# A change to a kernel

A Trainium2 kernel in Tile for eight cores. Each change is traced through the code before it is run; then its result is given, and at the end why.

## The inputs

From the reference program:

~~~python
kernel_name = 'mk_conv_seq_d2_conv_nchw96_r4_8a7427'
~~~

The reference program's inputs, by name, type and shape, before any split over the cores:

~~~text
x: bfloat16 [32, 24, 56, 56]
L0_conv_conv_w: bfloat16 [24, 1, 7, 7]
L0_conv_conv_b: bfloat16 [24]
L0_conv_ln_g: bfloat16 [24]
L0_conv_ln_b: bfloat16 [24]
L0_conv_w1: bfloat16 [24, 96]
L0_conv_b1: bfloat16 [96]
L0_conv_w2: bfloat16 [96, 24]
L0_conv_b2: bfloat16 [24]
L0_conv_layer_scale: bfloat16 [24, 1, 1]
L1_conv_fc1_w: bfloat16 [24, 24]
L1_conv_fc1_b: bfloat16 [24]
L1_conv_fc1_s: bfloat16 [24]
L1_conv_fc1_t: bfloat16 [24]
L1_conv_ew: bfloat16 [48, 48]
L1_conv_eb: bfloat16 [48]
L1_conv_es: bfloat16 [48]
L1_conv_et: bfloat16 [48]
L1_conv_fc2_w: bfloat16 [24, 48]
L1_conv_fc2_b: bfloat16 [24]
L1_conv_fc2_s: bfloat16 [24]
L1_conv_fc2_t: bfloat16 [24]
~~~

## The kernel

This version passes the check below.

~~~python
import contextlib
import ml_dtypes
import numpy as np
import concourse.bass as bass
from concourse import mybir
BF = mybir.dt.bfloat16
F16 = mybir.dt.float16
F32 = mybir.dt.float32
ACT = mybir.ActivationFunctionType
OP = mybir.AluOpType
EN = mybir.EngineType
AX = mybir.AxisListType
PSUM = bass.MemoryType.PSUM
BIG = 30000.0
NPOS = 7
CH = 448
NT = 7
def input_shard_spec():
    return {"x": (("core_a", "core_b", "hbm"), None, None, None)}
def _tables():
    p = np.arange(128)
    ident = np.eye(128, dtype=np.float32)
    neg = np.zeros((128, 64), np.float32)
    neg[p, p % 64] = -BIG
    tri = np.zeros((128, 128), np.float32)
    same = (p[:, None] // 64) == (p[None, :] // 64)
    tri[(p[:, None] <= p[None, :]) & same] = 1.0
    tri += 64.0 * ident
    rep = np.zeros((128, 128), np.float32)
    for b in range(4):
        for c in range(24):
            rep[c, 32 * b + c] = 1.0
    flip = np.zeros((128, 128), np.float32)
    for hf in range(2):
        for m in range(56):
            flip[64 * hf + m, 64 * hf + 55 - m] = 1.0
    cb = np.concatenate([ident, rep, flip, tri, neg], axis=1)
    blk = np.zeros((128, 4), np.float32)
    live = p % 32 < 24
    blk[p[live], p[live] // 32] = 1.0
    pad = np.zeros((128, 2), np.float32)
    pad[p % 32 == 24, 0] = 1.0
    pad[(p % 32 == 24) | (p % 32 == 25), 1] = 1.0
    cf = np.concatenate([ident, blk, pad], axis=1)
    return cb, cf
def kernel(tc, ins, outs):
    nc = tc.nc
    out = outs[0]
    cb_np, cf_np = _tables()
    cb_d = nc.inline_tensor(cb_np.astype(ml_dtypes.bfloat16), name="cbt")
    cf_d = nc.inline_tensor(cf_np.astype(np.float32), name="cft")
    zr_d = nc.inline_tensor(np.zeros((25, 400), ml_dtypes.bfloat16), name="zrt")
    q_d = nc.dram_tensor("qflat", (25 * 448,), BF)
    x = ins["x"]
    with contextlib.ExitStack() as es_:
        const = es_.enter_context(tc.tile_pool(name="const", bufs=1))
        lnst = contextlib.ExitStack()
        ln = lnst.enter_context(tc.tile_pool(name="ln", bufs=1))
        mst = es_.enter_context(tc.manual_schedule(engines={EN.PE, EN.Activation, EN.DVE, EN.Pool, EN.SP}))
        nc.sync.dma_start(out=bass.AP(q_d, 399, [[448, 24], [1, 49]]),
                          in_=ins["L0_conv_conv_w"][:, :, :, :].rearrange("c o a b -> c (o a b)"))
        nc.scalar.dma_start(out=bass.AP(q_d, 0, [[448, 25], [1, 399]]), in_=zr_d[:, 0:399])
        nc.scalar.dma_start(out=bass.AP(q_d, 11151, [[49, 1], [1, 49]]), in_=zr_d[0:1, 0:49])
        xs = ln.tile([128, 12, 4, 62], BF, name="xs")
        xsf = xs[:].rearrange("p c b w -> p (c b) w")
        nc.vector.memset(xsf[:, :, 0:3], 0.0)
        nc.vector.memset(xsf[:, :, 59:62], 0.0)
        ones = const.tile([128, 128], BF, name="ones")
        nc.vector.memset(ones[:], 1.0)
        ones1 = ones[0:1, :]
        T = ln.tile([128, 12 * 448], BF, name="T")
        for b in range(4):
            for cg in range(2):
                eng = nc.sync if cg == 0 else nc.scalar
                eng.dma_start(out=xs[64 * cg : 64 * cg + 56, :, b, 3:59],
                              in_=x[b, 12 * cg : 12 * cg + 12, :, :].rearrange("c h w -> h c w"))
        for cg in range(2):
            nc.gpsimd.dma_start(out=xs[64 * cg + 56 : 64 * cg + 64, :, :, 3:59],
                                in_=bass.AP(zr_d, 0, [[0, 8], [56, 48], [1, 56]]))
        for g in range(3):
            nc.sync.dma_start(out=T[:, g * 1792 : g * 1792 + 1736], in_=bass.AP(q_d, 35 + g * 1792, [[5376, 2], [7, 64], [1, 1736]]))
        cbias = const.tile([1, 24], BF, name="cbias")
        nc.gpsimd.dma_start(out=cbias[:], in_=ins["L0_conv_conv_b"][:].unsqueeze(0))
        cb = const.tile([128, 576], BF, name="cb")
        ident = cb[:, 0:128]
        rep = cb[:, 128:256]
        flip = cb[:, 256:384]
        tri = cb[:, 384:512]
        negI = cb[:, 512:576].unsqueeze(1).broadcast_to([128, 7, 64])
        vn = const.tile([24, 10], BF, name="vn")
        names = ["L0_conv_ln_g", "L0_conv_ln_b", "L1_conv_fc1_s", "L1_conv_fc1_b", "L1_conv_fc1_t",
                 "L1_conv_fc2_s", "L1_conv_fc2_b", "L1_conv_fc2_t", "L0_conv_layer_scale", "L0_conv_b2"]
        def load_v(i, eng):
            a = ins[names[i]]
            a = a[:, :, :].rearrange("c a b -> c (a b)") if names[i] == "L0_conv_layer_scale" else a[:].unsqueeze(1)
            eng.dma_start(out=vn[:, i : i + 1], in_=a)
        w1n = const.tile([25, 96], BF, name="w1n")
        w2n = const.tile([96, 24], BF, name="w2n")
        fc1n = const.tile([24, 24], BF, name="fc1n")
        cf = const.tile([128, 134], F32, name="cf")
        identf = cf[:, 0:128]
        blk4 = cf[:, 128:132]
        pad1 = cf[:, 132:133]
        pad2 = cf[:, 133:134]
        for i in (8, 9, 0, 1, 2, 3, 4, 5, 6, 7):
            load_v(i, nc.gpsimd)
        nc.scalar.dma_start(out=w2n[:], in_=ins["L0_conv_w2"][:, :])
        nc.scalar.dma_start(out=fc1n[:], in_=ins["L1_conv_fc1_w"][:, :])
        nc.scalar.dma_start(out=w1n[0:24, :], in_=ins["L0_conv_w1"][:, :])
        nc.scalar.dma_start(out=w1n[24:25, :], in_=ins["L0_conv_b1"][:].unsqueeze(0))
        nc.sync.dma_start(out=cb[:], in_=cb_d[:, :])
        nc.sync.dma_start(out=cf[:], in_=cf_d[:, :])
        xc = const.tile([128, 3136], BF, name="xc")
        nc.vector.memset(xc[:], 0.0)
        for b in range(4):
            nc.sync.dma_start(out=xc[32 * b : 32 * b + 24, :], in_=x[b, :, :, :].rearrange("c h w -> c (h w)"))
        ewn = const.tile([48, 48], BF, name="ewn")
        nc.sync.dma_start(out=ewn[:], in_=ins["L1_conv_ew"][:, :])
        fc2n = const.tile([24, 48], BF, name="fc2n")
        nc.sync.dma_start(out=fc2n[:], in_=ins["L1_conv_fc2_w"][:, :])
        on = const.tile([48, 3], BF, name="on")
        for i, n in enumerate(["L1_conv_eb", "L1_conv_es", "L1_conv_et"]):
            nc.sync.dma_start(out=on[:, i : i + 1], in_=ins[n][:].unsqueeze(1))
        zT = const.tile([128, 2, 14, 2, 56], F16, name="zT")
        epsv = const.tile([128, 1], F32, name="epsv")
        nc.vector.memset(epsv[:], 1e-5)
        def ztile(name, shape, dt, dst=None):
            t_ = const.tile(shape, dt, name=name)
            nc.gpsimd.memset(t_[:], 0.0)
            return t_
        halfm = const.tile([128, 16], F32, name="halfm")
        nc.gpsimd.memset(halfm[:], -0.5)
        w1p = ztile("w1p", [128, 4, 96], BF)
        rep25 = ztile("rep25", [25, 4, 32], BF)
        f1r = ztile("f1r", [24, 4, 32], BF)
        f1bd = ztile("f1bd", [128, 128], BF)
        f1T = ztile("f1T", [24, 4, 32], F32)
        er = ztile("er", [48, 3, 32], BF)
        WA = ztile("WA", [128, 2, 64], BF)
        WS = ztile("WS", [128, 2, 64], BF)
        WB = ztile("WB", [128, 2, 48], BF)
        f2r = ztile("f2r", [24, 128], BF)
        fc2p = ztile("fc2p", [112, 2, 128], BF)
        z = ln.tile([128, 2, 56, 32], F16, name="z")
        nc.gpsimd.memset(z[:, :, :, 24:32], 0.0)
        identh = const.tile([128, 128], F16, name="identh")
        nc.gpsimd.tensor_copy(out=identh[:], in_=flip)
        nc.gpsimd.tensor_copy(out=rep25[:, :, 0:25], in_=ident[0:25, 0:25].unsqueeze(1).broadcast_to([25, 4, 25]))
        nc.gpsimd.tensor_copy(out=f1r[:, :, 0:24], in_=fc1n[:].unsqueeze(1).broadcast_to([24, 4, 24]))
        V = const.tile([128, 10], F32, name="V")
        lng, lnb, f1s, f1b, f1t, f2s, f2b, f2t, lsv, b2v = [V[:, i : i + 1] for i in range(10)]
        lnbp = const.tile([128, 1], F32, name="lnbp")
        w2Tl = const.tile([24, 96], F32, name="w2Tl")
        F2h = const.tile([96, 24], F16, name="F2h")
        F2l = const.tile([96, 24], BF, name="F2l")
        vb = const.tile([128, 1], F32, name="vb")
        ybias = const.tile([128, 1], F32, name="ybias")
        obias = const.tile([128, 1], F32, name="obias")
        w2l = const.tile([96, 24], BF, name="w2l")
        def acopy(o, i, **kw):
            nc.scalar.activation(out=o, in_=i, func=ACT.Copy, **kw)
        def prep_v(pw):
            nc.tensor.matmul(pw[:, 0:10], lhsT=rep[0:24, :], rhs=vn[:], start=True, stop=True)
            nc.vector.tensor_copy(out=V[:], in_=pw[:, 0:10])
            nc.vector.tensor_tensor(out=lnbp[:], in0=lnb, in1=pad1, op=OP.add)
            nc.vector.tensor_tensor(out=vb[:], in0=lsv, in1=b2v, op=OP.mult)
        def prep_w1(pw):
            nc.tensor.matmul(pw[:, 0:96], lhsT=rep25[:].rearrange("p a b -> p (a b)"), rhs=w1n[:], start=True, stop=True)
            for b in range(4):
                acopy(w1p[32 * b : 32 * b + 32, b, :], pw[32 * b : 32 * b + 32, 0:96])
        def prep_w2(pw):
            nc.tensor.matmul(pw[0:24, 0:96], lhsT=w2n[:], rhs=ident[0:96, 0:96], start=True, stop=True)
            nc.scalar.activation(out=w2Tl[:], in_=pw[0:24, 0:96], func=ACT.Identity, scale=lsv[0:24, :])
        def prep_fc1(pw):
            nc.tensor.matmul(pw[:, 0:24], lhsT=f1r[:].rearrange("p a b -> p (a b)"), rhs=ident[0:24, 0:24], start=True, stop=True)
            for b in range(4):
                acopy(f1bd[32 * b : 32 * b + 32, 32 * b : 32 * b + 24], pw[32 * b : 32 * b + 32, 0:24])
            acopy(f1T[:, :, 0:24], pw[0:24, 0:24].unsqueeze(1).broadcast_to([24, 4, 24]))
        def prep_F2(pw):
            nc.tensor.matmul(pw[0:96, 0:24], lhsT=w2Tl[:], rhs=f1T[:, 0, 0:24], start=True, stop=True)
            nc.vector.tensor_copy(out=F2h[:], in_=pw[0:96, 0:24])
            nc.vector.tensor_tensor(out=F2l[:], in0=pw[0:96, 0:24], in1=F2h[:], op=OP.subtract)
        def prep_yb(pw):
            nc.tensor.matmul(pw[:, 0:1], lhsT=f1T[:].rearrange("p a b -> p (a b)"), rhs=vb[0:24, :], start=True, stop=True)
            nc.vector.tensor_tensor(out=ybias[:], in0=pw[:, 0:1], in1=f1b, op=OP.add)
            nc.vector.tensor_scalar(out=ybias[:], in0=ybias[:], scalar1=f1s, scalar2=f1t, op0=OP.mult, op1=OP.add)
            nc.vector.tensor_tensor(out=ybias[:], in0=ybias[:], in1=pad2, op=OP.add)
        with tc.tile_pool(name="ps1", bufs=1, space=PSUM) as ps1, \
             tc.tile_pool(name="psw", bufs=1, space=PSUM) as psw, \
             lnst:
            cps = [ps1.tile([128, 512], F32, name=f"cp{k}") for k in range(6)]
            stat = psw.tile([128, 512], F32, name="stat", tag="st")
            pw = psw.tile([128, 512], F32, name="pw", tag="pw")
            def warm(n):
                for _ in range(n):
                    nc.tensor.matmul(pw[:].rearrange("p (a b) -> p a b", a=4), lhsT=ones[:], rhs=ones[:].unsqueeze(1).broadcast_to([128, 4, 128]),
                                     start=True, stop=True)
            warm(26)
            sq0 = const.tile([1, 1], F32, name="sq0")
            nc.scalar.activation(out=sq0[:], in_=ones[0:1, 0:1], func=ACT.Sqrt)
            psum_ = ln.tile([128, 6, 112], F32, name="psum_")
            sq = ln.tile([128, 6, 4, 112], BF, name="sq")
            def conv(i, hooks={}):
                for cg in range(2):
                    nc.tensor.matmul(cps[2 * i + cg][:, 0:448], lhsT=ones1,
                                     rhs=cbias[:, 12 * cg + 4 * i : 12 * cg + 4 * i + 4].unsqueeze(2).broadcast_to([1, 4, 112]),
                                     start=True, stop=False, skip_group_check=True)
                for c4 in range(4):
                    c = 4 * i + c4
                    for dx in range(7):
                        for cg in range(2):
                            r0 = 64 * cg
                            for hf in range(2):
                                nc.tensor.matmul(
                                    cps[2 * i + cg][64 * hf : 64 * hf + 56, c4 * 112 : c4 * 112 + 112].rearrange("p (a b) -> p a b", a=2),
                                    lhsT=T[r0 : r0 + 64, c * 448 : c * 448 + 392].rearrange("p (m d) -> p d m", d=7)[:, dx, :],
                                    rhs=xs[r0 : r0 + 64, c, hf::2, dx : dx + 56],
                                    start=False, stop=(dx == 6 and c4 == 3), skip_group_check=True,
                                    tile_position=(r0, 64 * hf))
                    for f in hooks.get(c4, ()):
                        f()
                for cg in range(2):
                    bk = 2 * i + cg
                    nc.vector.tensor_reduce(out=psum_[:, bk, :], in_=cps[bk][:, 0:448].rearrange("p (c n) -> p n c", c=4), axis=AX.X, op=OP.add)
                    if bk:
                        nc.vector.tensor_tensor(out=psum_[:, 0, :], in0=psum_[:, 0, :], in1=psum_[:, bk, :], op=OP.add)
            svar = (stat[:, 128:184], pw[:, 128:184])
            def center(bk, ip):
                sl = slice(56 * ip, 56 * ip + 56)
                ob = cps[bk][:, 0:448].rearrange("p (c n) -> p c n", c=4)[:, :, sl]
                nc.tensor.matmul(ob, lhsT=ident, rhs=mh[:, sl].unsqueeze(1).broadcast_to([128, 4, 56]), start=False, stop=False, skip_group_check=True)
                nc.tensor.matmul(ob, lhsT=ident, rhs=ml[:, sl].unsqueeze(1).broadcast_to([128, 4, 56]), start=False, stop=True, skip_group_check=True)
                nc.scalar.activation(out=sq[:, bk, :, sl], in_=ob, func=ACT.Square)
            def squares(bk, ip):
                for c4 in range(4):
                    nc.tensor.matmul(svar[ip], lhsT=ident, rhs=sq[:, bk, c4, 56 * ip : 56 * ip + 56], start=(bk == 0 and c4 == 0),
                                     stop=(bk == 5 and c4 == 3), skip_group_check=True)
            def rstd(ip):
                nc.scalar.activation(out=rs[:, 56 * ip : 56 * ip + 56], in_=svar[ip], func=ACT.Sqrt, bias=epsv[:], scale=1.0 / 24)
            def scale(ip):
                r = rs[:, 56 * ip : 56 * ip + 56]
                nc.vector.reciprocal(out=r, in_=r)
                for bk in range(6):
                    c0 = 12 * (bk % 2) + 4 * (bk // 2)
                    nc.vector.tensor_tensor(
                        out=z[:, ip, :, c0 : c0 + 4].rearrange("p n c -> p c n"),
                        in0=cps[bk][:, 0:448].rearrange("p (c n) -> p c n", c=4)[:, :, 56 * ip : 56 * ip + 56],
                        in1=r.unsqueeze(1).broadcast_to([128, 4, 56]), op=OP.mult)
            def P(f):
                return lambda: f(pw)
            conv(0)
            conv(1, {3: [P(prep_v)]})
            conv(2, {0: [P(prep_w2)], 2: [P(prep_fc1)], 3: [P(prep_w1)]})
            warm(7)
            mh = ln.tile([128, 112], BF, name="mh")
            ml = ln.tile([128, 112], BF, name="ml")
            rs = ln.tile([128, 112], F32, name="rs")
            nc.vector.tensor_scalar(out=mh[:], in0=psum_[:, 0, :], scalar1=-1.0 / 24, scalar2=None, op0=OP.mult)
            nc.vector.scalar_tensor_tensor(out=ml[:], in0=psum_[:, 0, :], scalar=-1.0 / 24, in1=mh[:], op0=OP.mult, op1=OP.subtract)
            for bk in range(6):
                center(bk, 0)
                if bk:
                    squares(bk - 1, 0)
            center(0, 1)
            squares(5, 0)
            center(1, 1)
            squares(0, 1)
            rstd(0)
            scale(0)
            for bk in range(2, 6):
                center(bk, 1)
                squares(bk - 1, 1)
            squares(5, 1)
            rstd(1)
            nc.scalar.activation(out=sq0[:], in_=rs[0:1, 56:57], func=ACT.Gelu)
            scale(1)
            for ip in range(2):
                for wq in range(4):
                    n = 4 if wq < 3 else 2
                    pz = psw.tile([128, 4, 128], F32, name="pz", tag=("st", "pw")[wq % 2])
                    for k in range(n):
                        wb = wq * 4 + k
                        nc.tensor.matmul(pz[:, k, :], lhsT=z[:, ip, 4 * wb : 4 * wb + 4, :].rearrange("p a b -> p (a b)"),
                                         rhs=identh[:], start=True, stop=True)
                    zo = zT[:, ip, wq * 4 : wq * 4 + n]
                    zi = pz[:, 0:n, :].rearrange("p k (f h) -> p k f h", f=2)[:, :, :, 0:56]
                    if ip == 0 or wq % 2 == 0:
                        nc.scalar.activation(out=zo, in_=zi, func=ACT.Identity, scale=lng, bias=lnbp[:])
                    else:
                        nc.vector.tensor_scalar(out=zo, in0=zi, scalar1=lng, scalar2=lnbp[:], op0=OP.mult, op1=OP.add)
        on32 = const.tile([48, 4], F32, name="on32")
        dw = const.tile([48, 24], F32, name="dw")
        er4 = const.tile([48, 3, 4, 32], BF, name="er4")
        def prep_edges():
            nc.vector.tensor_copy(out=on32[:, 0:3], in_=on[:])
            esv = on32[:, 1:2]
            nc.vector.tensor_scalar(out=on32[:, 3:4], in0=on32[:, 0:1], scalar1=esv, scalar2=on32[:, 2:3], op0=OP.mult, op1=OP.add)
            nc.vector.tensor_tensor(out=dw[:], in0=ewn[:, 0:24], in1=ewn[:, 24:48], op=OP.subtract)
            nc.vector.tensor_scalar(out=er[:, 0, 0:24], in0=dw[:], scalar1=esv, scalar2=None, op0=OP.mult)
            nc.vector.tensor_scalar(out=er[:, 1, 0:24], in0=ewn[:, 24:48], scalar1=esv, scalar2=None, op0=OP.mult)
            nc.vector.tensor_scalar(out=er[:, 2, 0:24], in0=ewn[:, 0:24], scalar1=esv, scalar2=None, op0=OP.mult)
            nc.vector.tensor_copy(out=er[:, 0, 24:25], in_=on32[:, 3:4])
            nc.vector.tensor_tensor(out=er[:, 0, 25:26], in0=on32[:, 3:4], in1=er[:, 0, 24:25], op=OP.subtract)
            nc.vector.tensor_copy(out=er[:, 2, 24:26], in_=er[:, 0, 24:26])
            nc.vector.tensor_copy(out=er4[:], in_=er[:].unsqueeze(2).broadcast_to([48, 3, 4, 32]))
            pe = psm.tile([128, 3, 48], F32, name="pe", tag="sm")
            for kd in range(3):
                nc.tensor.matmul(pe[:, kd, :], lhsT=er4[:, kd].rearrange("p a b -> p (a b)"), rhs=ident[0:48, 0:48], start=True, stop=True)
            for kd, W in ((1, WB), (0, WA), (2, WS)):
                for b in range(4):
                    sl = slice(32 * b, 32 * b + 32)
                    nc.vector.tensor_copy(out=W[sl, b % 2, 0:48], in_=pe[sl, kd, :])
        def prep_out():
            for j in range(2):
                nc.vector.tensor_scalar(out=f2r[:, 64 * j : 64 * j + 48], in0=fc2n[:], scalar1=f2s[0:24, :], scalar2=None, op0=OP.mult)
            pf2 = psm.tile([112, 24], F32, name="pf2", tag="sm")
            nc.tensor.matmul(pf2[:], lhsT=f2r[:, 0:112], rhs=ident[0:24, 0:24], start=True, stop=True)
            for j in range(2):
                for u in range(2):
                    b = 2 * (j ^ u) + u
                    nc.vector.tensor_copy(out=fc2p[64 * j : 64 * j + 48, u, 32 * b : 32 * b + 24], in_=pf2[64 * j : 64 * j + 48, :])
            pl = psm.tile([96, 24], F32, name="pl", tag="sm")
            nc.tensor.matmul(pl[:], lhsT=w2Tl[:], rhs=identf[0:24, 0:24], start=True, stop=True)
            nc.vector.tensor_copy(out=w2l[:], in_=pl[:])
            nc.vector.tensor_scalar(out=obias[:], in0=f2s, scalar1=f2b, scalar2=f2t, op0=OP.mult, op1=OP.add)
            nc.vector.tensor_tensor(out=obias[:], in0=obias[:], in1=vb[:], op=OP.add)
        psm = es_.enter_context(tc.tile_pool(name="psm", bufs=4, space=PSUM, reuse_waits="tile"))
        psg = es_.enter_context(tc.tile_pool(name="psg", bufs=2, space=PSUM, reuse_waits="tile"))
        wk = es_.enter_context(tc.tile_pool(name="wk", bufs=2, reuse_waits="tile"))
        rcv = const.tile([128, 8, NT, CH], BF, name="rcv")
        ov = out[:, :, :, :].rearrange("(r b) c h w -> b c r (h w)", b=4)
        cc = es_.enter_context(tc.collective(replica_groups=[list(range(8))], shared_outs=[rcv[:]], sems=NT))
        offs = [0, 128, 256, 320]
        st = [dict() for _ in range(NT)]
        def wt(t, name, shape, dt, bufs=2):
            st[t][name] = wk.tile(shape, dt, name=name, bufs=bufs)
            return st[t][name]
        def hidden(t, b):
            h0 = 8 * t
            if b == 0:
                wt(t, "g", [96, 4, CH], F16, 7)
            g = st[t]["g"]
            hf, ip = b % 2, b // 2
            ph = psm.tile([96, CH], F32, name="ph", tag="sm")
            pv4 = ph[:].rearrange("p (s r k) -> p s r k", s=7, r=8)
            for wp in range(4):
                nc.tensor.matmul(pv4[:, :, :, wp::4].rearrange("p s r k -> p s k r"), lhsT=w1p[:, wp, :],
                                 rhs=zT[:, ip, :, hf, h0 : h0 + 8], start=True, stop=True, skip_group_check=True)
            nc.scalar.activation(out=g[:, b, :], in_=ph[:], func=ACT.Gelu)
        def ystage(t):
            h0 = 8 * t
            g = st[t]["g"]
            py = psm.tile([128, CH], F32, name="py", tag="sm")
            xv = xc[:, h0 * 56 : h0 * 56 + CH].rearrange("p (r s k) -> p s r k", r=8, s=7)
            nc.tensor.matmul(py[:], lhsT=f1bd[:], rhs=xv, start=True, stop=False, skip_group_check=True)
            for W in (F2h, F2l):
                for b in range(4):
                    nc.tensor.matmul(py[32 * b : 32 * b + 24, :], lhsT=W[:], rhs=g[:, b, :], start=False, stop=(W is F2l),
                                     skip_group_check=True, tile_position=(0, 32 * b))
            y32 = wt(t, "y32", [128, CH], F32, 6)
            nc.scalar.activation(out=y32[:], in_=py[:], func=ACT.Identity, scale=f1s, bias=ybias[:])
            ysq = wt(t, "ysq", [128, CH], F32)
            (nc.vector if t == 0 else nc.gpsimd).tensor_tensor(out=ysq[:], in0=y32[:], in1=y32[:], op=OP.mult)
            ybf = wt(t, "ybf", [128, CH], BF, 7)
            nc.gpsimd.tensor_copy(out=ybf[:], in_=y32[:])
        def norms(t):
            ysq = st[t]["ysq"]
            pn = psm.tile([128, 4, 4], F32, name="pn", tag="sm")
            for k in range(4):
                nc.tensor.matmul(pn[:, k, :], lhsT=ysq[:, offs[k] : offs[k] + 128], rhs=blk4, start=True, stop=True)
            n2 = wt(t, "n2", [128, 16], F32)
            nc.vector.tensor_scalar(out=n2[:], in0=pn[:].rearrange("p a b -> p (a b)"), scalar1=1e-24, scalar2=None, op0=OP.max)
        def rsq(t):
            rn = wt(t, "rn", [128, 16], F32)
            nc.gpsimd.tensor_tensor(out=rn[:], in0=st[t]["n2"][:], in1=halfm[:], op=OP.pow)
            rh = wt(t, "rh", [128, 16], BF, 7)
            nc.gpsimd.tensor_copy(out=rh[:], in_=rn[:])
            rl = wt(t, "rl", [128, 16], BF, 7)
            nc.gpsimd.tensor_tensor(out=rl[:], in0=rn[:], in1=rh[:], op=OP.subtract)
        def normed(t):
            pr = psm.tile([128, CH], F32, name="pr", tag="sm")
            for k in range(4):
                for r in (st[t]["rh"], st[t]["rl"]):
                    for b in range(4):
                        nc.tensor.matmul(pr[32 * b : 32 * b + 32, offs[k] : offs[k] + 128],
                                         lhsT=r[:, 4 * k + b : 4 * k + b + 1].broadcast_to([128, 32]), rhs=ident,
                                         start=(r is st[t]["rh"]), stop=(r is st[t]["rl"]), skip_group_check=True, tile_position=(0, 32 * b))
            xn = wt(t, "xn", [128, CH], F16)
            nc.vector.tensor_tensor(out=xn[:], in0=st[t]["y32"][:], in1=pr[:], op=OP.mult)
        def simil(t):
            xn = st[t]["xn"]
            S = [psm.tile([128, CH], F32, name=f"S{v}", tag="sm") for v in range(2)]
            for v in range(2):
                nc.tensor.matmul(S[v][:].rearrange("p (s j) -> p s j", s=NPOS), lhsT=ident, rhs=negI, start=True, stop=False, skip_group_check=True)
            for p in range(NPOS):
                for b in range(4):
                    v, u = b // 2, b % 2
                    a = xn[32 * b : 32 * b + 24, p * 64 : p * 64 + 64]
                    nc.tensor.matmul(S[v][64 * u : 64 * u + 64, p * 64 : p * 64 + 64], lhsT=a, rhs=a,
                                     start=False, stop=(p == NPOS - 1), skip_group_check=True, tile_position=(32 * b, 64 * u))
            st[t]["S"] = S
        def topk(t):
            S = st[t]["S"]
            m8 = wt(t, "m8", [128, 2, NPOS, 8], F32)
            mask = wt(t, "mask", [128, NPOS, 2, 64], BF)
            for v in range(2):
                for p in range(NPOS):
                    nc.vector.max(out=m8[:, v, p, :], in_=S[v][:, p * 64 : p * 64 + 64])
                nc.vector.tensor_tensor(out=mask[:, :, v, :], in0=S[v][:].rearrange("p (s j) -> p s j", s=NPOS),
                                        in1=m8[:, v, :, 7:8].broadcast_to([128, NPOS, 64]), op=OP.is_ge)
        def masksT(t, h):
            mask = st[t]["mask"]
            if h == 0:
                wt(t, "mTs", [128, 896], BF)
            lo_, n = 4 * h, (4 if h == 0 else 3)
            mT = psm.tile([128, n * 128], F32, name="mT", tag="sm")
            for k in range(n):
                nc.tensor.matmul(mT[:, k * 128 : k * 128 + 128], lhsT=mask[:, lo_ + k].rearrange("p a b -> p (a b)"), rhs=ident,
                                 start=True, stop=True, skip_group_check=True)
            nc.scalar.activation(out=st[t]["mTs"][:, lo_ * 128 : (lo_ + n) * 128], in_=mT[:], func=ACT.Copy)
        def ranks(t, h):
            if h == 0:
                wt(t, "rank", [128, 896], BF)
            lo_, n = 512 * h, (512 if h == 0 else 384)
            pR = psm.tile([128, n], F32, name="pR", tag="sm")
            nc.tensor.matmul(pR[:], lhsT=tri, rhs=st[t]["mTs"][:, lo_ : lo_ + n], start=True, stop=True)
            nc.scalar.activation(out=st[t]["rank"][:, lo_ : lo_ + n], in_=pR[:], func=ACT.Copy)
        def onehot(t, parts=((0, 896),)):
            OH = wt(t, "OH", [128, 8, 896], BF)
            for c0, c1 in parts:
                for k in range(8):
                    nc.vector.tensor_scalar(out=OH[:, k, c0:c1], in0=st[t]["rank"][:, c0:c1], scalar1=65.0 + k, scalar2=None, op0=OP.is_equal)
        def nodesB(t, h):
            ybf = st[t]["ybf"]
            if h == 0:
                wt(t, "Bs", [128, NPOS, 2, 48], BF)
            lo_, n = 4 * h, (4 if h == 0 else 3)
            pB = psm.tile([128, n, 96], F32, name="pB", tag="sm")
            for k in range(n):
                p = lo_ + k
                for v in range(2):
                    nc.tensor.matmul(pB[64 * v : 64 * v + 64, k, :], lhsT=ybf[64 * v : 64 * v + 64, p * 64 : p * 64 + 64],
                                     rhs=WB[64 * v : 64 * v + 64].rearrange("p a b -> p (a b)"),
                                     start=True, stop=True, skip_group_check=True, tile_position=(64 * v, 64 * v))
            nc.scalar.activation(out=st[t]["Bs"][:, lo_ : lo_ + n].rearrange("p k u o -> p (k u o)"),
                                 in_=pB[:].rearrange("p k o -> p (k o)"), func=ACT.Copy)
        def gather(t, p):
            if p == 0:
                wt(t, "H", [112, 9, 2, CH], BF)
            ybf, Bs, OH, H = st[t]["ybf"], st[t]["Bs"], st[t]["OH"], st[t]["H"]
            G = psg.tile([128, 2, 512], F32, name="G")
            for b in range(4):
                v, u = b // 2, b % 2
                j = v ^ u
                yb = ybf[64 * v : 64 * v + 64, p * 64 : p * 64 + 64].unsqueeze(1).broadcast_to([64, 8, 64])
                nc.tensor.matmul(G[64 * j : 64 * j + 64, u, :], lhsT=WA[64 * v : 64 * v + 64, u, :], rhs=yb, start=True, stop=False,
                                 skip_group_check=True, tile_position=(64 * v, 64 * j))
            for b in range(4):
                v, u = b // 2, b % 2
                j = v ^ u
                oh = OH[64 * v : 64 * v + 64, :, p * 128 + u * 64 : p * 128 + u * 64 + 64]
                nc.tensor.matmul(G[64 * j : 64 * j + 48, u, :], lhsT=Bs[64 * v : 64 * v + 64, p, u, :], rhs=oh, start=False, stop=True,
                                 skip_group_check=True, tile_position=(64 * v, 64 * j))
            nc.scalar.activation(out=H[:, 0:8, :, p * 64 : p * 64 + 64].rearrange("p k u i -> p u k i"),
                                 in_=G[0:112].rearrange("p u (k i) -> p u k i", k=8), func=ACT.Gelu)
        def selfterm(t):
            ybf, H = st[t]["ybf"], st[t]["H"]
            G = psg.tile([128, 2, 512], F32, name="G")
            for b in range(4):
                v, u = b // 2, b % 2
                j = v ^ u
                nc.tensor.matmul(G[64 * j : 64 * j + 64, u, 0:CH], lhsT=WS[64 * v : 64 * v + 64, u, :], rhs=ybf[64 * v : 64 * v + 64, :],
                                 start=True, stop=True, skip_group_check=True, tile_position=(64 * v, 64 * j))
            nc.scalar.activation(out=H[:, 8, :, :], in_=G[0:112, :, 0:CH], func=ACT.Gelu)
        def tree0(t):
            Hf = st[t]["H"][:].rearrange("p k w n -> p k (w n)")
            M4 = wt(t, "M4", [112, 4, 896], BF, 1)
            nc.vector.tensor_tensor(out=M4[:], in0=Hf[:, 0:4], in1=Hf[:, 4:8], op=OP.max)
        def tree(t):
            M4 = st[t]["M4"]
            Hf = st[t]["H"][:].rearrange("p k w n -> p k (w n)")
            nc.vector.tensor_tensor(out=M4[:, 0:2], in0=M4[:, 0:2], in1=M4[:, 2:4], op=OP.max)
            nc.vector.tensor_tensor(out=M4[:, 0], in0=M4[:, 0], in1=M4[:, 1], op=OP.max)
            HM = wt(t, "HM", [112, 2, CH], BF)
            nc.vector.tensor_tensor(out=HM[:].rearrange("p w n -> p (w n)"), in0=M4[:, 0], in1=Hf[:, 8], op=OP.max)
        def final(t):
            h0 = 8 * t
            HM, g = st[t]["HM"], st[t]["g"]
            pf = psm.tile([128, CH], F32, name="pf", tag="sm")
            pfn = pf[:].rearrange("p (r s k) -> p s r k", r=8, s=7)
            for u in range(2):
                nc.tensor.matmul(pfn, lhsT=fc2p[:, u, :], rhs=HM[:, u, :], start=(u == 0), stop=False, skip_group_check=True)
            for b in range(4):
                nc.tensor.matmul(pfn[32 * b : 32 * b + 24], lhsT=w2l[:], rhs=g[:, b, :], start=False, stop=False,
                                 skip_group_check=True, tile_position=(0, 32 * b))
            nc.tensor.matmul(pf[:], lhsT=ident, rhs=xc[:, h0 * 56 : h0 * 56 + CH], start=False, stop=True, skip_group_check=True)
            ot = wt(t, "ot", [128, CH], BF)
            nc.scalar.activation(out=ot[:], in_=pf[:], func=ACT.Identity, bias=obias[:])
        def send(t):
            h0 = 8 * t
            inc = cc.remote_dma_broadcast_einops(rcv[:, :, t, :], st[t]["ot"][:], remote_sem=cc.sems[t], repeat="R p f -> S p R f")
            cc.wait_inc(cc.sems[t], inc, acquire=[rcv[:, :, t, :]])
            for b in range(4):
                nc.sync.dma_start(out=ov[b, :, :, h0 * 56 : h0 * 56 + CH], in_=rcv[32 * b : 32 * b + 24, :, t, :])
        def ok(t):
            return 0 <= t < NT
        def hid(t, bs=range(4)):
            for b in bs:
                hidden(t, b)
        def two(f, t):
            f(t, 0)
            f(t, 1)
        hid(0, (0, 1))
        for f in (prep_F2, prep_yb):
            f(psm.tile([128, 128], F32, name="pp", tag="sm"))
        hid(0, (2, 3))
        ystage(0)
        hid(1, (0, 1))
        norms(0)
        rsq(0)
        hid(1, (2, 3))
        ystage(1)
        prep_edges()
        hid(2)
        ystage(2)
        normed(0)
        simil(0)
        topk(0)
        norms(1)
        rsq(1)
        two(nodesB, 0)
        hid(3)
        two(masksT, 0)
        norms(2)
        two(ranks, 0)
        onehot(0, ((0, 512), (512, 896)))
        rsq(2)
        ystage(3)
        normed(1)
        prep_out()
        simil(1)
        for i in range(NT + 1):
            a, x_, b_, c, d = i + 4, i + 2, i + 1, i, i - 1
            if ok(c):
                gather(c, 0)
            if ok(b_):
                topk(b_)
            if ok(a):
                hid(a, (0, 1))
            if ok(c):
                gather(c, 1)
            if ok(a):
                hid(a, (2, 3))
            if ok(x_):
                normed(x_)
            if ok(c):
                gather(c, 2)
            if ok(a):
                ystage(a)
            if ok(d):
                tree0(d)
                tree(d)
            if ok(b_):
                two(masksT, b_)
            if ok(c):
                gather(c, 3)
            if ok(b_):
                two(ranks, b_)
            if ok(a - 1) and a - 1 >= 3:
                norms(a - 1)
                rsq(a - 1)
            if ok(c):
                gather(c, 4)
            if ok(b_):
                two(nodesB, b_)
                onehot(b_)
            if ok(d):
                final(d)
                send(d)
            if ok(c):
                gather(c, 5)
            if ok(x_):
                simil(x_)
            if ok(c):
                gather(c, 6)
                selfterm(c)
~~~

## The check

Each version is built for the chip and then run in the instruction-level simulator with its race detector on. The run must end, and the outputs must be finite and agree with the reference within bounds. A version can fail by a data race, a semaphore race, a deadlock, NaN or inf, wrong values, a read of memory that it has not written, or a refusal by the build. The simulator fills memory that was never written with NaN and refuses most reads of bytes that still belong to an earlier tile. Tile gives a tile its slot at its first write; tiles of one tag take their slots in the order in which the code first writes them, while other ready work may be reordered; a deadlock over slots is found when the kernel is built. The race detector takes semaphore waits and drains, with what follows from them, as order. Queue order serves between TensorE's matmuls and transposes, except in the row-tile case below; on another engine it does not order a compute instruction's write after an earlier compute instruction's read, whatever the distance. It also counts as data races, when nothing orders them, two engines on one PSUM bank and 32-partition quadrant, reads included; two matmuls from different row tiles of one tiling mode into one bank and quadrant; and two Pool instructions in which different Q7 cores both read or both write the same 16 partitions, the cores being counted from each operand's start partition. A wait on an engine's compute instruction covers its earlier compute instructions. Most reads of SBUF or PSUM bytes last written under another tensor's name are refused, padding included.

## Change 1, to the kernel above

~~~diff
--- before.py
+++ after.py
@@ -57,10 +57,13 @@
         lnst = contextlib.ExitStack()
         ln = lnst.enter_context(tc.tile_pool(name="ln", bufs=1))
         mst = es_.enter_context(tc.manual_schedule(engines={EN.PE, EN.Activation, EN.DVE, EN.Pool, EN.SP}))
-        nc.sync.dma_start(out=bass.AP(q_d, 399, [[448, 24], [1, 49]]),
-                          in_=ins["L0_conv_conv_w"][:, :, :, :].rearrange("c o a b -> c (o a b)"))
-        nc.scalar.dma_start(out=bass.AP(q_d, 0, [[448, 25], [1, 399]]), in_=zr_d[:, 0:399])
-        nc.scalar.dma_start(out=bass.AP(q_d, 11151, [[49, 1], [1, 49]]), in_=zr_d[0:1, 0:49])
+        cw = ln.tile([24, 49], BF, name="cw")
+        nc.sync.dma_start(out=cw[:], in_=ins["L0_conv_conv_w"][:, :, :, :].rearrange("c o a b -> c (o a b)"))
+        nc.scalar.dma_start(out=bass.AP(q_d, 0, [[10809, 2], [1, 57]]), in_=zr_d[0:2, 0:57])
+        qt = ln.tile([24, 7, 64], BF, name="qt")
+        nc.vector.memset(qt[:], 0.0)
+        nc.vector.tensor_copy(out=qt[:, :, 0:7], in_=cw[:].rearrange("c (a b) -> c b a", a=7))
+        nc.sync.dma_start(out=bass.AP(q_d, 57, [[448, 24], [1, 448]]), in_=qt[:].rearrange("c a b -> c (a b)"))
         xs = ln.tile([128, 12, 4, 62], BF, name="xs")
         xsf = xs[:].rearrange("p c b w -> p (c b) w")
         nc.vector.memset(xsf[:, :, 0:3], 0.0)
@@ -78,7 +81,7 @@
             nc.gpsimd.dma_start(out=xs[64 * cg + 56 : 64 * cg + 64, :, :, 3:59],
                                 in_=bass.AP(zr_d, 0, [[0, 8], [56, 48], [1, 56]]))
         for g in range(3):
-            nc.sync.dma_start(out=T[:, g * 1792 : g * 1792 + 1736], in_=bass.AP(q_d, 35 + g * 1792, [[5376, 2], [7, 64], [1, 1736]]))
+            nc.sync.dma_start(out=T[:, g * 1792 : g * 1792 + 1784], in_=bass.AP(q_d, 5 + g * 1792, [[5376, 2], [1, 64], [1, 1784]]))
         cbias = const.tile([1, 24], BF, name="cbias")
         nc.gpsimd.dma_start(out=cbias[:], in_=ins["L0_conv_conv_b"][:].unsqueeze(0))
         cb = const.tile([128, 576], BF, name="cb")
@@ -188,7 +191,7 @@
         with tc.tile_pool(name="ps1", bufs=1, space=PSUM) as ps1, \
              tc.tile_pool(name="psw", bufs=1, space=PSUM) as psw, \
              lnst:
-            cps = [ps1.tile([128, 512], F32, name=f"cp{k}") for k in range(6)]
+            cps = [ps1.tile([128, 512], F32, name=f"cp{k}", tag=f"cp{k}") for k in range(6)]
             stat = psw.tile([128, 512], F32, name="stat", tag="st")
             pw = psw.tile([128, 512], F32, name="pw", tag="pw")
             def warm(n):
@@ -213,7 +216,7 @@
                             for hf in range(2):
                                 nc.tensor.matmul(
                                     cps[2 * i + cg][64 * hf : 64 * hf + 56, c4 * 112 : c4 * 112 + 112].rearrange("p (a b) -> p a b", a=2),
-                                    lhsT=T[r0 : r0 + 64, c * 448 : c * 448 + 392].rearrange("p (m d) -> p d m", d=7)[:, dx, :],
+                                    lhsT=T[r0 : r0 + 64, (c * 7 + dx) * 64 : (c * 7 + dx) * 64 + 56],
                                     rhs=xs[r0 : r0 + 64, c, hf::2, dx : dx + 56],
                                     start=False, stop=(dx == 6 and c4 == 3), skip_group_check=True,
                                     tile_position=(r0, 64 * hf))
@@ -257,27 +260,23 @@
             rs = ln.tile([128, 112], F32, name="rs")
             nc.vector.tensor_scalar(out=mh[:], in0=psum_[:, 0, :], scalar1=-1.0 / 24, scalar2=None, op0=OP.mult)
             nc.vector.scalar_tensor_tensor(out=ml[:], in0=psum_[:, 0, :], scalar=-1.0 / 24, in1=mh[:], op0=OP.mult, op1=OP.subtract)
-            for bk in range(6):
-                center(bk, 0)
-                if bk:
-                    squares(bk - 1, 0)
-            center(0, 1)
-            squares(5, 0)
-            center(1, 1)
-            squares(0, 1)
-            rstd(0)
+            for ip in range(2):
+                for bk in range(6):
+                    center(bk, ip)
+                    if bk or ip:
+                        squares((bk - 1) % 6, ip if bk else 0)
+                    if ip == 1 and bk == 1:
+                        rstd(0)
+            squares(5, 1)
             scale(0)
-            for bk in range(2, 6):
-                center(bk, 1)
-                squares(bk - 1, 1)
-            squares(5, 1)
             rstd(1)
             nc.scalar.activation(out=sq0[:], in_=rs[0:1, 56:57], func=ACT.Gelu)
             scale(1)
             for ip in range(2):
                 for wq in range(4):
                     n = 4 if wq < 3 else 2
-                    pz = psw.tile([128, 4, 128], F32, name="pz", tag=("st", "pw")[wq % 2])
+                    pz = (psw.tile([128, 4, 128], F32, name="pz", tag=("st", "pw")[wq % 2]) if ip == 0
+                          else ps1.tile([128, 4, 128], F32, name="pz", tag=f"cp{wq}"))
                     for k in range(n):
                         wb = wq * 4 + k
                         nc.tensor.matmul(pz[:, k, :], lhsT=z[:, ip, 4 * wb : 4 * wb + 4, :].rearrange("p a b -> p (a b)"),
@@ -483,19 +482,23 @@
             nc.vector.tensor_tensor(out=M4[:, 0], in0=M4[:, 0], in1=M4[:, 1], op=OP.max)
             HM = wt(t, "HM", [112, 2, CH], BF)
             nc.vector.tensor_tensor(out=HM[:].rearrange("p w n -> p (w n)"), in0=M4[:, 0], in1=Hf[:, 8], op=OP.max)
-        def final(t):
+        def final(t, on_act):
             h0 = 8 * t
             HM, g = st[t]["HM"], st[t]["g"]
             pf = psm.tile([128, CH], F32, name="pf", tag="sm")
             pfn = pf[:].rearrange("p (r s k) -> p s r k", r=8, s=7)
+            xv = xc[:, h0 * 56 : h0 * 56 + CH]
             for u in range(2):
                 nc.tensor.matmul(pfn, lhsT=fc2p[:, u, :], rhs=HM[:, u, :], start=(u == 0), stop=False, skip_group_check=True)
             for b in range(4):
-                nc.tensor.matmul(pfn[32 * b : 32 * b + 24], lhsT=w2l[:], rhs=g[:, b, :], start=False, stop=False,
+                nc.tensor.matmul(pfn[32 * b : 32 * b + 24], lhsT=w2l[:], rhs=g[:, b, :], start=False, stop=not on_act,
                                  skip_group_check=True, tile_position=(0, 32 * b))
-            nc.tensor.matmul(pf[:], lhsT=ident, rhs=xc[:, h0 * 56 : h0 * 56 + CH], start=False, stop=True, skip_group_check=True)
             ot = wt(t, "ot", [128, CH], BF)
-            nc.scalar.activation(out=ot[:], in_=pf[:], func=ACT.Identity, bias=obias[:])
+            if on_act:
+                nc.tensor.matmul(pf[:], lhsT=ident, rhs=xv, start=False, stop=True, skip_group_check=True)
+                nc.scalar.activation(out=ot[:], in_=pf[:], func=ACT.Identity, bias=obias[:])
+            else:
+                nc.vector.scalar_tensor_tensor(out=ot[:], in0=pf[:], scalar=obias[:], in1=xv, op0=OP.add, op1=OP.add)
         def send(t):
             h0 = 8 * t
             inc = cc.remote_dma_broadcast_einops(rcv[:, :, t, :], st[t]["ot"][:], remote_sem=cc.sems[t], repeat="R p f -> S p R f")
@@ -515,32 +518,30 @@
             f(psm.tile([128, 128], F32, name="pp", tag="sm"))
         hid(0, (2, 3))
         ystage(0)
-        hid(1, (0, 1))
+        hid(1, (0,))
         norms(0)
         rsq(0)
-        hid(1, (2, 3))
+        hid(1, (1, 2, 3))
         ystage(1)
         prep_edges()
-        hid(2)
-        ystage(2)
         normed(0)
         simil(0)
         topk(0)
         norms(1)
         rsq(1)
+        hid(2)
         two(nodesB, 0)
-        hid(3)
         two(masksT, 0)
-        norms(2)
+        ystage(2)
         two(ranks, 0)
         onehot(0, ((0, 512), (512, 896)))
+        normed(1)
+        norms(2)
         rsq(2)
-        ystage(3)
-        normed(1)
+        simil(1)
         prep_out()
-        simil(1)
         for i in range(NT + 1):
-            a, x_, b_, c, d = i + 4, i + 2, i + 1, i, i - 1
+            a, x_, b_, c, d = i + 3, i + 2, i + 1, i, i - 1
             if ok(c):
                 gather(c, 0)
             if ok(b_):
@@ -566,16 +567,16 @@
                 gather(c, 3)
             if ok(b_):
                 two(ranks, b_)
-            if ok(a - 1) and a - 1 >= 3:
-                norms(a - 1)
-                rsq(a - 1)
+            if ok(a):
+                norms(a)
+                rsq(a)
             if ok(c):
                 gather(c, 4)
             if ok(b_):
                 two(nodesB, b_)
                 onehot(b_)
             if ok(d):
-                final(d)
+                final(d, not ok(a))
                 send(d)
             if ok(c):
                 gather(c, 5)
~~~

### Trace

1. The hunks, in order.
 - Filter staging: new SBUF tiles `cw` [24,49] and `qt` [24,7,64] in `ln`. Zeros go to `q_d` with AP [[10809,2],[1,57]]; `qt` goes to `q_d` at 57.
 - `T` loads: width 1784, source offset 5, partition step 1.
 - `cps`: explicit tags `cp0`..`cp5`.
 - Conv `lhsT`: a contiguous 56-column slice of `T`.
 - LayerNorm loop refolded, with `scale(0)` later. The `pz` tiles of ip=1 move to `ps1` tags `cp0`..`cp3`.
 - `final(t, on_act)`: a DVE finish reading `pf`, `obias` and `xc`.
 - Prologue reordered; the lead of `a` goes from 4 to 3; `norms(a)`/`rsq(a)` in the same trip; `final(d, not ok(a))`.

2. Filter values. The copy takes `cw` as "c (a b) -> c b a", so `qt[c,dx,dy]` is weight (dy,dx), and the other 57 slots of each 64 hold zeros from the memset. In DRAM the weight sits at 57+448c+64dx+dy. `T[64cg+k, 1792g+f]` holds q[5+1792g+5376cg+k+f], and the matmul takes f giving 448c+64dx+m. Equality needs k+m = 52+dy. The old form was 35+7k+7m = 399+7dy, which is also k+m = 52+dy. The same Toeplitz band results.

3. Does a neighbouring dx block leak in? The next block is 64 further, at k+m = 116..122. With m at most 55 and k at most 63, k+m reaches 118, so rows k = 61..63 see foreign weights. Those rows of `xs` are zero: columns 3:59 of partitions 56..63 of each half come from `zr_d`, and columns 0:3 and 59:62 from the memsets. The leak multiplies zero by finite weights. The previous block would need k+m of at most -6, which cannot occur.

4. Are all `q_d` bytes read also written? The main store covers 57 to 57+24*448-1 = 10808. The zero store covers 0..56 and 10809..10865, inside 11200. Reads run from 5 to 5+3584+5376+63+1783 = 10811. All are written, and the three ranges are disjoint. The source `zr_d[0:2, 0:57]` lies within [25,400].

5. Are all `T` columns read also written? c=3, dx=6 ends at 27*64+55 = 1783, inside the first 1784. c=4 starts at 28*64 = 1792, the next block. c=11, dx=6 ends at 83*64+55 = 5367, the last column of 3584+1784. Gap columns 1784..1791 are never read.

6. Order of the staging. SP loads `cw`, DVE does memset and copy, then SP stores `qt`, then the `T` loads read it. These are tracked accesses on tiles and on the `q_d` tensor, and each dependence points back in code order, so no loop of queues forms. The copy is bf16 SBUF to SBUF on VectorE at partition 0. `ln` grows by about 1 KB; it closes before `wk` opens, so the later peak is unchanged.

7. LayerNorm loop by hand. For ip=0: center(0,0); center(1,0), squares(0,0); up to center(5,0), squares(4,0). For ip=1, bk=0: center(0,1), squares((-1)%6=5, 0). For bk=1: center(1,1), squares(0,1), rstd(0). Trips 2..5 give squares(1..4,1), then squares(5,1) follows. Each (bk,ip) appears once. The `start` for `svar[0]` is in `stat` and for `svar[1]` in `pw`, so the two open sums lie in different banks and neither `first_mm` clears the other; the Trainium skill's PSUM page makes clearing a matter of bank and quadrants. rstd(0) follows squares(5,0).

8. Does late `scale(0)` read disturbed data? center(bk,1) writes only columns 56..111 of each 112 group, while `scale(0)` reads columns 0..55. Same-bank accesses by PE and DVE get semaphores from Tile. `rs` halves are disjoint.

9. The `pz` tiles in `cp0`..`cp3`. With bufs=1 the first write waits for every accessor of `cps[wq]`; the last is the bank's read in `scale(1)`, earlier in code. The shape is 4*128*4 = 2048 bytes, one bank. Every transpose matmul has `start=True`, and only `k < n` is read back, so old bytes are not seen under the new name. For ip=0, `stat` and `pw` are free after rstd(0) and rstd(1), both earlier. No slot cycle.

10. `final` on DVE. `on_act` is `not ok(i+3)`: false for i=1..3 (d=0..2), true for i=4..7 (d=3..6). In the DVE form `pf` is written on all 128 partitions by the two `fc2p` matmuls, the first with start, and then the `w2l` matmuls add onto 24 rows per block. `in0` is PSUM and `in1` is SBUF bf16, so only one tensor input comes from PSUM, which the PSUM page allows; `obias` is an fp32 [128,1] scalar, all starting at partition 0. `pf` viewed flat is (r s k), image order, the same as `xv`. The sum pf + obias + x equals the ACT form. Rows 24..31 of `xc` are zero.

11. Does `ot` keep its order when its writer alternates between DVE and ACT? It has two slots, and ot(2) must wait for the broadcast of ot(0); that release depends on the tile's accessors and not on the writer's engine, so it holds.

12. Prologue order. ystage(0..2), norms and rsq each precede normed of the same t: rsq(0) before normed(0), rsq(1) before normed(1), rsq(2) before the loop. hidden(1,0) allocates `g` before (1,2,3). nodesB(0) follows prep_edges and ystage(0). onehot(0) follows ranks(0).

13. Loop trips. i=0: a=3, x_=2, b_=1, c=0; normed(2) uses rh(2) from the prologue; ystage(3), norms(3), rsq(3). i=1: normed(3) uses those. i=3: a=6, the last. i=4: normed(6) uses rsq(6) of i=3, and no further a. Tiles 0..6 are covered. `ysq` and `n2` with two slots are read in the same trip.

14. Can `sm` deadlock with `prep_out` now between simil(1) and topk(1)? Tiles in order: pr, pn, S0, S1, pf2, pl. pf2 and pl take the slots of pr and pn, which xn and n2 release earlier. The next `sm` tile is ph of hid(3), after topk(1) has read S0 and S1. Exactly four are live; it fits. In later trips no `sm` tile lies between simil and topk. In the prologue topk(0) follows simil(0) directly.

15. Weighing. The riskiest new access is the Toeplitz read at rows 61..63, closed by the zeroed `xs` rows; next is the four-slot hold around `prep_out`, which just fits. No fault has been found, so the forecast is a pass.

Verdict before the run: it passes the check (chance of passing: 88 in 100).

### Result

The version passed the check.

## Why change 1 passed

A near version produced NaN or inf:

~~~text
concourse.bass_interp.WorkerFailure: Worker process crashed during simulation: 1 (exit code 1), 2 (exit code 1), 3 (exit code 1), 4 (exit code 1), 5 (exit code 1), 6 (exit code 1), 7 (exit code 1), 8 (exit code 1)
Worker 1 raised bass_rust.NonfiniteError: qflat has 6 nan elements, 0.002627522421524664%
(The other workers' errors are in this exception's `raised`, and on stderr.)
~~~

From that version to this one:

~~~diff
--- before.py
+++ after.py
@@ -60,5 +60,5 @@
         cw = ln.tile([24, 49], BF, name="cw")
         nc.sync.dma_start(out=cw[:], in_=ins["L0_conv_conv_w"][:, :, :, :].rearrange("c o a b -> c (o a b)"))
-        nc.scalar.dma_start(out=bass.AP(q_d, 0, [[57, 1], [1, 57]]), in_=zr_d[0:1, 0:57])
+        nc.scalar.dma_start(out=bass.AP(q_d, 0, [[10809, 2], [1, 57]]), in_=zr_d[0:2, 0:57])
         qt = ln.tile([24, 7, 64], BF, name="qt")
         nc.vector.memset(qt[:], 0.0)
~~~

The tail of `qflat` is the place where the staging could most easily have broken. The `qt` store fills 57 to 57+24·448−1 = 10808. The last `T` load (g=2, second half) starts at 5+3584+5376 = 8965 and reaches 8965+63+1783 = 10811, three elements further.

`bass.AP(q_d, 0, [[10809, 2], [1, 57]])` holds it: its second row zeroes 10809 to 10865. The near version's `[[57, 1], [1, 57]]` zeroed only 0 to 56.

Elements 10809, 10810 and 10811 are reached by 3, 2 and 1 pairs of partition and column, six reads in all. That is the message's "6 nan elements", and 6 of 128·1784 = 228352 is its percentage.

Those six reads would land in rows 61 to 63 of the second half (partitions 125 to 127), in six of the nine places of the last three columns (5365 to 5367) of the c=11, dx=6 slice, which the convolution uses. The zeroed `xs` rows would not help, since NaN times zero is NaN.

The rule is the check's own: memory never written holds NaN. For the rest, the band condition k+m = 52+dy is unchanged, and neighbouring weights meet only zero rows.

The trace in hindsight. The forecast was right. Step 4 decided it: it set the reads' end, 10811, against the stores' ends, 10808 and 10865, exactly the margin that the near version lacked. Step 3's zero rows lean on it, as they need finite values in `T`. The pass settles, for the build and the simulator, the slot hold of step 14 and the reuse of `cp0` to `cp3` in step 9; the chip was not run.

To carry over. When a change repacks a scratch buffer in DRAM and reads it back through overlapping windows, compute the last element of the last window and check that some store covers it, padding included, even where the values meet zeros.
